# A change to a kernel

A Trainium2 kernel in raw Bass. Each change is traced through the code before it is run; then its result is given, and at the end why.

## The inputs

The reference program's inputs, by name, type and shape:

~~~text
r_dense_features: float32 [512, 128]
ids: int32 [512, 26]
tbl_0: float32 [1250, 128]
tbl_1: float32 [1000, 128]
tbl_2: float32 [1250, 128]
tbl_3: float32 [1250, 128]
tbl_4: float32 [12500, 128]
tbl_5: float32 [1250, 128]
tbl_6: float32 [125000, 128]
tbl_7: float32 [1000, 128]
tbl_8: float32 [12500, 128]
tbl_9: float32 [1250, 128]
tbl_10: float32 [1250, 128]
tbl_11: float32 [1250, 128]
tbl_12: float32 [12500, 128]
tbl_13: float32 [1000, 128]
tbl_14: float32 [12500, 128]
tbl_15: float32 [12500, 128]
tbl_16: float32 [1000, 128]
tbl_17: float32 [12500, 128]
tbl_18: float32 [1250, 128]
tbl_19: float32 [1000, 128]
tbl_20: float32 [1250, 128]
tbl_21: float32 [1000, 128]
tbl_22: float32 [12500, 128]
tbl_23: float32 [1000, 128]
tbl_24: float32 [1250, 128]
tbl_25: float32 [1000, 128]
W_top1: float32 [607, 512]
b_top1: float32 [512]
W_top2: float32 [512, 256]
b_top2: float32 [256]
W_top3: float32 [256, 1]
~~~

## The kernel

This version passes the check below. Lines that stand in the diff are not repeated here, as marked.

~~~python
from contextlib import ExitStack
import numpy as np
import concourse.bass as bass
from concourse import mybir
F32 = mybir.dt.float32
F32R = mybir.dt.float32r
I32 = mybir.dt.int32
ALU = mybir.AluOpType
ACT = mybir.ActivationFunctionType
TABLES = 26
FEATURES = TABLES + 1
# ... lines 12 to 30 stand in the diff
            for i in range(PAIR_PARTS):
                c = 4 * i + k
                if g >= FEATURES or c >= COLUMNS:
                    yield 32 * k + g, i, None, False
                elif c + 1 <= g <= c + 13:
                    yield 32 * k + g, i, (c, g), False
                elif c + COLUMNS < FEATURES and g != c + COLUMNS:
                    yield 32 * k + g, i, (min(g, c + COLUMNS), max(g, c + COLUMNS)), True
                else:
                    yield 32 * k + g, i, None, False
def pieces():
    whole = [(n * BLOCK, BLOCK) for n in range(7)]
    return whole + [(7 * BLOCK, UNIT), (7 * BLOCK + UNIT, UNIT)]
PIECES = pieces()
# ... lines 45 to 51 stand in the diff
    tiles, units, blocks = batch // P, batch // UNIT, batch // BLOCK
    tile_blocks, quads = P // BLOCK, BLOCK // 4
# ... lines 54 to 63 stand in the diff
        def psum(name, shape):
# ... lines 65 to 76 stand in the diff
        w_pairs_sb = sbuf("w_pairs_sb", [P, PAIR_PARTS, hidden1])
        w_dense_sb = sbuf("w_dense_sb", [P, 2, hidden1])
        w_dense_sum = sbuf("w_dense_sum", [P, hidden1])
        w2_sb = sbuf("w2_sb", [P, n1, hidden2])
        columns_sb = sbuf("columns_sb", [P, n1 + n2 + n2])
        b1_sb, b2_sb, w3_sb = columns_sb[:, 0:n1], columns_sb[:, n1:n1 + n2], columns_sb[:, n1 + n2:n1 + 2 * n2]
        hidden1_t = sbuf("hidden1_t", [P, n1, P])
# ... lines 84 to 112 stand in the diff
        layer1_done, layer1_out = sem("layer1_done"), sem("layer1_out")
        layer2_done, layer2_out, layer2_out_dve = sem("layer2_done"), sem("layer2_out"), sem("layer2_out_dve")
# ... lines 115 to 122 stand in the diff
        def turned_at(what):
# ... lines 124 to 130 stand in the diff
            count = len(range(k, COLUMNS, 4))
            first, size = PIECES[n]
            b, nq = first % P + j, size // 4
            at = 2 * COLUMNS * (j % 2)
            src = gram_ps[32 * j:32 * j + FEATURES, n % 2, 0:nq, at:at + 2 * COLUMNS].rearrange("p q (h c) -> p q h c", h=2)
            src = src[:, :, :, k:k + 4 * (count - 1) + 1:4].rearrange("p q h i -> p h i q")
# ... lines 137 to 144 stand in the diff
        spare = [gram_ps[:, n, h * (quads // 2):h * (quads // 2) + 2, :].rearrange("p q c -> p (q c)")
                 for n in range(2) for h in range(2)]
# ... lines 147 to 167 stand in the diff
                sp.dma_start(w2_sb[:, :, :], w2.rearrange("(c p) n -> p c n", p=P)).then_inc(weights_in, 16)
                for t in range(tiles - 2):
                    sp.wait_ge(y_out, t + 1)
                    sp.dma_start(y_line[:, t * P:(t + 1) * P], y_row[0:1, t * P:(t + 1) * P]).then_inc(y_stored, 16)
                sp.wait_ge(y_out, tiles)
                sp.dma_start(y_line[:, (tiles - 2) * P:], y_row[0:1, (tiles - 2) * P:]).then_inc(y_stored, 16)
                sp.wait_ge(y_stored, 16 * (tiles - 1))
# ... lines 175 to 206 stand in the diff
                    if u // 2 >= RING:
# ... lines 208 to 277 stand in the diff
                    act.wait_ge(gram_done, n + 1)
                    for j in ((0,) if n == 7 else (0, 1)):
                        for k in range(4):
                            last = act.copy(*pair_block(n, j, k))
                    last.then_inc(pairs_act, 1)
                def layer1_relu(t, at):
                    for m in range(n1):
                        if t < tiles - 1:
                            act.wait_ge(layer1_done, (t + 1) * n1)
                        else:
                            act.wait_ge(layer1_done, t * n1 + m + 1)
                        nc.scalar.activation(hidden1_t[:, m, :], at[m], ACT.Relu, bias=b1_sb[:, m:m + 1]).then_inc(layer1_out, 1)
                def layer2_relu(t, at, parts=range(n2)):
                    act.wait_ge(layer2_done, t + 1)
                    for m in parts:
                        nc.scalar.activation(hidden2_t[:, t % 2, m, :], at[m], ACT.Relu, bias=b2_sb[:, m:m + 1]).then_inc(layer2_out, 1)
                def results(t, at):
# ... lines 295 to 326 stand in the diff
                pairs_of_act(7)
                pairs_of_act(8)
                layer2_relu(2, layer2_at)
                results(2, layer3_at)
                layer1_relu(tiles - 1, last_layer1_at)
                layer2_relu(tiles - 1, last_layer2_at, range(n2 - 1))
                results(tiles - 1, last_layer3_at)
            @block.vector
            def _(dve):
# ... lines 336 to 372 stand in the diff
                    place_whole(n)
                dve.wait_ge(weights_in, 16 * n_weight_loads)
                nc.vector.tensor_tensor(w_dense_sum[:, :], w_dense_sb[:, 0, :], w_dense_sb[:, 1, :], ALU.add).then_inc(w_dense_summed, 1)
                dve.wait_ge(whole_made, n_hot)
                def pairs_of_dve(n):
                    dve.wait_ge(gram_done, n + 1)
                    for j in ((1, 2, 3) if n == 7 else (2, 3)):
                        for k in range(4):
                            last = nc.vector.tensor_copy(*pair_block(n, j, k))
                    last.then_inc(pairs_dve, 1)
                def fold(n):
                    dve.wait_ge(pairs_act, n + 1)
                    dve.wait_ge(pairs_dve, n + 1)
                    first, size = PIECES[n]
                    b = first % P
                    both = pairs[:, first // P % 2, :, :, b:b + size]
                    late = late_sb[:, :].rearrange("p (i o) -> p i o", o=1).broadcast_to([P, PAIR_PARTS, size])
                    nc.vector.copy_predicated(both[:, 0], late, both[:, 1]).then_inc(folded, 1)
                pairs_of_dve(0)
                fold(0)
# ... lines 393 to 410 stand in the diff
                pairs_of_dve(8)
                fold(7)
                fold(8)
                dve.wait_ge(layer2_done, tiles)
                nc.vector.tensor_scalar(hidden2_t[:, (tiles - 1) % 2, n2 - 1, :], last_layer2_at[n2 - 1], b2_sb[:, n2 - 1:n2], 0.0,
                                        ALU.add, ALU.max).then_inc(layer2_out_dve, 1)
            @block.tensor
            def _(pe):
                def bank_free(what):
                    if turn_of(what) >= 2:
                        pe.wait_ge(placed, turn_of(what) - 1)
                def turn_unit(u):
                    bank_free(u)
                    pe.wait_ge(rows_in[u], 16 * GROUPS)
                    for m in range(GROUPS):
                        out = turned_unit(u)[:, :, m * TOGETHER:(m + 1) * TOGETHER].rearrange("p b s -> p s b")
# ... lines 427 to 437 stand in the diff
                    of = first // BLOCK
                    pe.wait_ge(whole_placed, of + 1)
                    pe.wait_ge(last_placed, 1)
                    pe.wait_ge(placed, turn_of((first + size) // UNIT - 1) + 1)
                    if n < 2:
                        pe.wait_ge(whole_made, n_hot - 1 + n)
                    else:
                        pe.wait_ge(pairs_act, n - 1)
                        pe.wait_ge(pairs_dve, n - 1)
                    for q in range(size // 4):
                        for h in range(2):
                            b = ring_at(of) + first % BLOCK + q * 4 + 2 * h
                            last = nc.tensor.matmul(gram_ps[64 * h:64 * h + SLOTS + FEATURES, n % 2, q, 0:4 * COLUMNS],
                                                    flat_features[:, b * SLOTS:b * SLOTS + SLOTS + FEATURES],
                                                    features_t[:, b:b + 2, 0:2 * COLUMNS], start=True, stop=True)
                    last.then_inc(gram_done, 1)
                def layer1_dense(t, m, at):
                    nc.tensor.matmul(at[m], w_dense_sum[:, m * P:(m + 1) * P], whole_t[:, 0, t * P:(t + 1) * P], start=True, stop=False)
                def layer1_pairs(t, m, at):
                    pe.wait_ge(folded, pieces_through((t + 1) * P))
                    for i in range(PAIR_PARTS):
                        last = nc.tensor.matmul(at[m], w_pairs_sb[:, i, m * P:(m + 1) * P], pairs[:, t % 2, 0, i, :],
                                                start=False, stop=(i == PAIR_PARTS - 1))
                    last.then_inc(layer1_done, 1)
                def layer1(t, parts):
                    if t >= 1:
                        pe.wait_ge(layer1_out, t * n1)
                    for m in parts:
                        layer1_dense(t, m, layer1_at)
                        layer1_pairs(t, m, layer1_at)
                def layer2(t, at):
                    pe.wait_ge(layer1_out, (t + 1) * n1)
                    if t >= 1:
                        pe.wait_ge(y_out, t)
                    for m in range(n2):
                        for i in range(n1):
                            last = nc.tensor.matmul(at[m], w2_sb[:, i, m * P:(m + 1) * P],
                                                    hidden1_t[:, i, :], start=(i == 0), stop=(i == n1 - 1))
                    last.then_inc(layer2_done, 1)
                def layer3(t, at, of_act=n2):
                    pe.wait_ge(layer2_out, t * n2 + of_act)
                    for i in range(n2):
                        last = nc.tensor.matmul(at, w3_sb[:, i:i + 1], hidden2_t[:, t % 2, i, :], start=(i == 0), stop=(i == n2 - 1))
                    last.then_inc(layer3_done, 1)
                pe.wait_ge(ident_made, 1)
# ... lines 483 to 553 stand in the diff
                for m in range(n1):
                    layer1_pairs(tiles - 1, m, last_layer1_at)
                for i in range(n1):
                    pe.wait_ge(layer1_out, (tiles - 1) * n1 + i + 1)
                    for m in range(n2):
                        last = nc.tensor.matmul(last_layer2_at[m], w2_sb[:, i, m * P:(m + 1) * P],
                                                hidden1_t[:, i, :], start=(i == 0), stop=(i == n1 - 1))
                last.then_inc(layer2_done, 1)
                pe.wait_ge(layer2_out_dve, 1)
                layer3(tiles - 1, last_layer3_at, of_act=n2 - 1)
def kernel(**inputs):
    import numpy as _np
    import concourse.bacc as _bacc
    from concourse import mybir as _mybir
    from concourse.bass_utils import run_bass_kernel_spmd as _run
    nc = _bacc.Bacc("TRN2", target_bir_lowering=False, num_devices=1)
    arrays = {}
    def give(name, a):
        a = _np.ascontiguousarray(a)
        arrays[f"in_{name}"] = a
        return nc.dram_tensor(f"in_{name}", a.shape, _mybir.dt.from_np(a.dtype), kind="ExternalInput").ap()
    w1 = _np.asarray(inputs["W_top1"])
    dim = inputs["r_dense_features"].shape[1]
    pair_row = {}
    for a in range(FEATURES):
        for b in range(a + 1, FEATURES):
            pair_row[a, b] = dim + len(pair_row)
    w_pairs = _np.zeros((128, PAIR_PARTS, w1.shape[1]), w1.dtype)
    late_rows = _np.zeros((128, PAIR_PARTS), _np.int32)
    for p, i, pair, late in pair_places():
        late_rows[p, i] = late
        if pair is not None:
            w_pairs[p, i] = w1[pair_row[tuple(sorted(FEATURE_OF[s] for s in pair))]]
    w_dense = _np.stack([w1[:dim], w1[dim + len(pair_row):]])
    columns = _np.concatenate([_np.asarray(inputs[n]).reshape(-1, 128).T for n in ("b_top1", "b_top2", "W_top3")], axis=1)
# ... lines 589 to 610 stand in the diff
        give("w2", inputs["W_top2"]),
        give("columns", columns),
        give("late_rows", late_rows),
    ]
    y = nc.dram_tensor("y", (inputs["ids"].shape[0], 1), _mybir.dt.float32, kind="ExternalOutput").ap()
    dlrm_program(nc, *args, y)
    r = _run(nc, [arrays], core_ids=[0])
    return r.results[0]["y"]
~~~

## The check

Each version is built for the chip and then run in the instruction-level simulator with its race detector on. The run must end, and the outputs must be finite and agree with the reference within bounds. A version can fail by a data race, a semaphore race, a deadlock, NaN or inf, wrong values, a read of memory that it has not written, or a refusal by the build. The simulator fills memory that was never written with NaN and refuses most reads of bytes that still belong to an earlier tile. The race detector takes semaphore waits and drains, with what follows from them, as order. Queue order serves between TensorE's matmuls and transposes, except in the row-tile case below; on another engine it does not order a compute instruction's write after an earlier compute instruction's read, whatever the distance. It also counts as data races, when nothing orders them, two engines on one PSUM bank and 32-partition quadrant, reads included; two matmuls from different row tiles of one tiling mode into one bank and quadrant; and two Pool instructions in which different Q7 cores both read or both write the same 16 partitions, the cores being counted from each operand's start partition. A wait on an engine's compute instruction covers its earlier compute instructions. Most reads of SBUF or PSUM bytes last written under another tensor's name are refused, padding included.

## Change 1, to the kernel above

~~~diff
--- before.py
+++ after.py
@@ -12,19 +12,24 @@
 SLOTS = 32
 COLUMNS = 14
 PAIR_PARTS = 4
-HOT = (1, 7, 13, 16, 19, 21, 23, 25)
-HOT_PARTS = 8
+HOT = (0, 1, 7, 13, 16, 19, 21, 23, 25)
+HOT_PARTS = (10, 8, 8, 8, 8, 8, 8, 8, 8)
+STEPS = ((0, 8, 2),) + tuple((n, 0, 8) for n in range(len(HOT)))
+STEP_PARTS = 8
 GATHERED = tuple(i for i in range(TABLES) if i not in HOT)
 UNIT, BLOCK = 32, 64
 TOGETHER = 4
 GROUPS = len(GATHERED) // TOGETHER
-REST = len(GATHERED) - TOGETHER * GROUPS
-GATHERS = 2 * GROUPS + 1
+UNITS_PER_TILE = 4
+GATHERS = UNITS_PER_TILE * GROUPS + 1
 RING = 3
-TURN_EARLY = {2: ("r0",), 3: (0,), 4: (1,), 5: ("r1", 2), 6: (3,), 7: ("r2", 4)}
+TURN_EARLY = {3: ("r0",), 4: (0,), 5: (1,), 6: (2,), 7: (3, "r1"), 8: (4,), 9: (5,)}
+EARLY = {2: ("r0",), 3: (0,), 4: (1,), 5: ("r1", 2), 6: (3,), 7: ("r2", 4)}
 EARLY = sum(len(w) for w in TURN_EARLY.values())
 WARM = 36
-FEATURE_OF = (0, *(1 + i for i in HOT), *(1 + i for i in GATHERED))
+FEATURE_OF = (0, *(1 + i for i in HOT[:-1]), 1 + GATHERED[-1], 1 + HOT[-1], *(1 + i for i in GATHERED[:-1]))
+LAST_HOT = len(HOT) + 1
+REST_SLOT = len(HOT)
 def pair_places():
     for k in range(4):
         for g in range(SLOTS):
@@ -45,7 +50,9 @@
 def pieces_through(sample):
     return sum(first + count <= sample for first, count in PIECES)
 def turn_of(what):
-    return 3 * int(what[1:]) if isinstance(what, str) else 3 * (what // 2) + 1 + what % 2
+    if isinstance(what, str):
+        return (UNITS_PER_TILE + 1) * int(what[1:])
+    return (UNITS_PER_TILE + 1) * (what // UNITS_PER_TILE) + 1 + what % UNITS_PER_TILE
 def dlrm_program(nc, ids, gathered_tables, hot_ids, hot_tables, dense, w_dense, w_pairs, w2, columns, late_rows, y):
     batch, dim = dense.shape
     P = 128
@@ -54,10 +61,11 @@
     hidden1, hidden2 = w_pairs.shape[2], w2.shape[1]
     n1, n2 = hidden1 // P, hidden2 // P
     n_hot = len(HOT)
-    ring, table_ring, ids_ring = 2 * HOT_PARTS, 3, 4
-    hot_list = [(n, c) for n in range(n_hot) for c in range(HOT_PARTS)]
+    table_ring, ids_ring = 3, 4
+    n_steps = len(STEPS)
+    hot_list = [(n, c) for n, (of, first, count) in enumerate(STEPS) for c in range(count)]
     act_share = [i for i, (n, c) in enumerate(hot_list) if c == 5]
-    assert GROUPS == 4 and REST * BLOCK == P and hidden1 == 512 and 1 + n_hot + len(GATHERED) == FEATURES
+    assert GROUPS == 4 and len(GATHERED) % TOGETHER == 1 and hidden1 == 512 and 1 + n_hot + len(GATHERED) == FEATURES
     with ExitStack() as ctx:
         def sbuf(name, shape, dt=F32):
             return ctx.enter_context(nc.sbuf_tensor(name, shape, dt))
@@ -65,12 +73,12 @@
             return ctx.enter_context(nc.psum_tensor(name, shape, F32))
         def sem(name):
             return ctx.enter_context(nc.semaphore(name))
-        ids_sb = sbuf("ids_sb", [P, blocks + 1, GATHERS], I32)
-        row_at = sbuf("row_at", [P, blocks, GATHERS], I32)
+        ids_sb = sbuf("ids_sb", [P, tiles + 1, GATHERS], I32)
+        row_at = sbuf("row_at", [P, tiles, GATHERS], I32)
         rows = sbuf("rows", [P, units, GROUPS, dim])
-        rest_rows = sbuf("rest_rows", [P, blocks, dim])
+        rest_rows = sbuf("rest_rows", [P, tiles, dim])
         dense_rows = sbuf("dense_rows", [P, tiles, dim])
-        whole_t = sbuf("whole_t", [P, 1 + n_hot, batch])
+        whole_t = sbuf("whole_t", [P, 2 + n_hot, batch])
         features_t = sbuf("features_t", [P, RING * BLOCK, SLOTS])
         pairs = sbuf("pairs", [P, 2, 2, PAIR_PARTS, P])
         late_sb = sbuf("late_sb", [P, PAIR_PARTS], I32)
@@ -84,29 +92,29 @@
         hidden2_t = sbuf("hidden2_t", [P, 2, n2, P])
         y_row = sbuf("y_row", [1, batch])
         ident = sbuf("ident", [P, P])
-        row_ids = sbuf("row_ids", [P, HOT_PARTS])
+        row_ids = sbuf("row_ids", [P, 2, max(HOT_PARTS)])
         hot_ids_sb = sbuf("hot_ids_sb", [P, ids_ring, batch], I32)
-        table_sb = sbuf("table_sb", [P, table_ring, HOT_PARTS * dim])
-        table_hi = sbuf("table_hi", [P, 3, HOT_PARTS * dim], F32R)
-        table_lo = sbuf("table_lo", [P, 3, HOT_PARTS * dim], F32R)
+        table_sb = sbuf("table_sb", [P, table_ring, STEP_PARTS * dim])
+        table_hi = sbuf("table_hi", [P, 3, STEP_PARTS * dim], F32R)
+        table_lo = sbuf("table_lo", [P, 3, STEP_PARTS * dim], F32R)
         distance = sbuf("distance", [P, 2, batch])
-        one_hot = sbuf("one_hot", [P, ring, batch], F32R)
+        one_hot = sbuf("one_hot", [P, 2, STEP_PARTS, batch], F32R)
         turn_ps = psum("turn_ps", [P, 2, 512])
         gram_ps = psum("gram_ps", [P, 2, quads, 2 * SLOTS])
         layer1_ps = psum("layer1_ps", [P, 512])
         layer2_ps = psum("layer2_ps", [P, 512])
         ids_in, dense_in, rows_found = sem("ids_in"), sem("dense_in"), sem("rows_found")
         hot_ids_in = [sem(f"hot_ids_in{n}") for n in range(n_hot)]
-        hot_in, half_in = [sem(f"hot_in{n}") for n in range(n_hot)], sem("half_in")
+        hot_in = [sem(f"hot_in{n}") for n in range(n_steps)]
         weights_in = sem("weights_in")
         w_dense_summed, start_zeroed = sem("w_dense_summed"), sem("start_zeroed")
         ident_zeroed, ident_made, row_ids_made = sem("ident_zeroed"), sem("ident_made"), sem("row_ids_made")
         hi_made, hi_banked, lo_made, distance_made = sem("hi_made"), sem("hi_banked"), sem("lo_made"), sem("distance_made")
         one_hot_dve, one_hot_act = sem("one_hot_dve"), sem("one_hot_act")
-        table_used, whole_made = sem("table_used"), sem("whole_made")
+        step_used, whole_made = sem("step_used"), sem("whole_made")
         dense_copied = sem("dense_copied")
         rows_in = [sem(f"rows_in{u}") for u in range(units)]
-        rest_in = [sem(f"rest_in{n}") for n in range(blocks)]
+        rest_in = [sem(f"rest_in{t}") for t in range(tiles)]
         turned, placed = sem("turned"), sem("placed")
         whole_placed, last_placed = sem("whole_placed"), sem("last_placed")
         gram_done, pairs_act, pairs_dve, folded = sem("gram_done"), sem("pairs_act"), sem("pairs_dve"), sem("folded")
@@ -115,8 +123,7 @@
         layer3_done, y_out, y_stored = sem("layer3_done"), sem("y_out"), sem("y_stored")
         n_weight_loads = 5
         slots = features_t[:, :, :].rearrange("p b s -> p s b")
-        first_gathered = 1 + n_hot
-        first_rest = first_gathered + TOGETHER * GROUPS
+        first_gathered = 2 + n_hot
         def ring_at(n):
             return n % RING * BLOCK
         flat_features = features_t[:, :, :].rearrange("p b s -> p (b s)")
@@ -124,7 +131,7 @@
             return turn_ps[:, turn_of(what) % 2, :]
         def unit_columns(u):
             at = ring_at(u // 2) + u % 2 * UNIT
-            return features_t[:, at:at + UNIT, first_gathered:first_rest]
+            return features_t[:, at:at + UNIT, first_gathered:FEATURES]
         def turned_unit(u):
             return turned_at(u).rearrange("p (b s) -> p b s", s=TOGETHER * GROUPS)
         def pair_block(n, j, k):
@@ -137,8 +144,24 @@
             return pairs[32 * k:32 * k + FEATURES, first // P % 2, :, 0:count, b:b + 4 * (nq - 1) + 1:4], src
         def hot_bank(n):
             return gram_ps[:, n % 2, 0:quads // 2, :].rearrange("p q c -> p (q c)")
-        half_banks = [layer1_ps[:, :], layer2_ps[:, :], gram_ps[:, 0, quads // 2:, :].rearrange("p q c -> p (q c)")]
-        half = HOT_PARTS * dim // 2
+        banks = [layer1_ps[:, :], layer2_ps[:, :], gram_ps[:, 0, quads // 2:, :].rearrange("p q c -> p (q c)")]
+        banked = [(n, c, min(count - c, 4)) for n, (of, first, count) in enumerate(STEPS) for c in range(0, count, 4)]
+        def banked_before(n):
+            return len([at for at in banked if at[0] < n])
+        def columns_of(c, count):
+            return slice(c * dim, (c + count) * dim)
+        def row_id(n, c):
+            of, first, count = STEPS[n]
+            return row_ids[:, int(HOT_PARTS[of] != STEP_PARTS), first + c:first + c + 1]
+        def last_of_table(n):
+            return n + 1 == n_steps or STEPS[n + 1][0] != STEPS[n][0]
+        def whole_slot(of):
+            return LAST_HOT if of == n_hot - 1 else 1 + of
+        def one_hot_at(i):
+            n, c = hot_list[i]
+            return one_hot[:, n % 2, c, :]
+        def parts_made(n, of_act):
+            return len([i for i, (m, c) in enumerate(hot_list) if m < n and (i in act_share) == of_act])
         layer1_at = [layer1_ps[:, m * P:(m + 1) * P] for m in range(n1)]
         layer2_at = [layer2_ps[:, m * P:(m + 1) * P] for m in range(n2)]
         layer3_at = layer2_ps[0:1, n2 * P:(n2 + 1) * P]
@@ -147,21 +170,26 @@
         last_layer1_at = [layer1_ps[:, 0:P], turn_ps[:, 0, 0:P], turn_ps[:, 1, 0:P], spare[3]]
         last_layer2_at = [spare[1], spare[2]]
         last_layer3_at = spare[0][0:1, :]
+        def table_of(n):
+            of, first, count = STEPS[n]
+            at = (sum(HOT_PARTS[:of]) + first) * dim
+            return hot_tables[:, at:at + count * dim]
         y_line = y.rearrange("(o b) c -> o (b c)", o=1)
         with nc.Block() as block:
             @block.sync
             def _(sp):
                 sp.dma_start(ids_sb[:, :, :], ids).then_inc(ids_in, 16)
-                for n in range(n_hot):
-                    if n >= ids_ring:
-                        sp.wait_ge(one_hot_dve, (HOT_PARTS - 1) * (n - ids_ring + 1))
-                        sp.wait_ge(one_hot_act, n - ids_ring + 1)
-                    sp.dma_start(hot_ids_sb[:, n % ids_ring, :], hot_ids[n:n + 1, :].broadcast_to([P, batch])).then_inc(hot_ids_in[n], 16)
+                for n, (of, first, count) in enumerate(STEPS):
+                    if of != STEPS[n - 1][0] or n == 0:
+                        if of >= ids_ring:
+                            sp.wait_ge(one_hot_dve, parts_made(n - ids_ring + 1, False))
+                            sp.wait_ge(one_hot_act, parts_made(n - ids_ring + 1, True))
+                        sp.dma_start(hot_ids_sb[:, of % ids_ring, :], hot_ids[of:of + 1, :].broadcast_to([P, batch])).then_inc(hot_ids_in[of], 16)
                     if n >= table_ring:
-                        sp.wait_ge(lo_made, 2 * (n - table_ring + 1))
-                    if n > 0:
-                        sp.dma_start(table_sb[:, n % table_ring, :], hot_tables[:, n, :]).then_inc(hot_in[n], 16)
-                    if n == 1:
+                        sp.wait_ge(lo_made, banked_before(n - table_ring + 1))
+                    if n >= 2:
+                        sp.dma_start(table_sb[:, n % table_ring, :], table_of(n)).then_inc(hot_in[n], 16)
+                    if n == 2:
                         sp.dma_start(dense_rows[:, :, :], dense.rearrange("(t p) d -> p t d", p=P)).then_inc(dense_in, 16)
                 sp.dma_start(w_dense_sb[:, :, :], w_dense.rearrange("c p n -> p c n")).then_inc(weights_in, 16)
                 sp.dma_start(w_pairs_sb[:, :, :], w_pairs).then_inc(weights_in, 16)
@@ -175,32 +203,33 @@
             @block.gpsimd
             def _(pool):
                 nc.gpsimd.memset(ident[:, :], 0.0).then_inc(ident_zeroed, 1)
-                nc.gpsimd.iota(row_ids[:, :], pattern=[[1, HOT_PARTS]], base=0, channel_multiplier=HOT_PARTS,
-                               allow_small_or_imprecise_dtypes=True).then_inc(row_ids_made, 1)
+                for kind, parts in enumerate((STEP_PARTS, max(HOT_PARTS))):
+                    nc.gpsimd.iota(row_ids[:, kind, 0:parts], pattern=[[1, parts]], base=0, channel_multiplier=parts,
+                                   allow_small_or_imprecise_dtypes=True).then_inc(row_ids_made, 1)
                 pool.wait_ge(ident_zeroed, 1)
                 nc.gpsimd.affine_select(out=ident[:, :], in_=ident[:, :], compare_op=ALU.not_equal, fill=1.0,
                                         base=0, pattern=[[-1, P]], channel_multiplier=1).then_inc(ident_made, 1)
                 pool.wait_ge(rows_found, 1)
-                for n in range(blocks):
-                    pool.indirect_dma_start(rest_rows[:, n, :], None, gathered_tables,
-                                            bass.IndirectOffsetOnAxis(ap=row_at[:, n, GATHERS - 1:GATHERS], axis=0)
-                                            ).then_inc(rest_in[n], 16)
-                    for h in range(2):
+                for t in range(tiles):
+                    pool.indirect_dma_start(rest_rows[:, t, :], None, gathered_tables,
+                                            bass.IndirectOffsetOnAxis(ap=row_at[:, t, GATHERS - 1:GATHERS], axis=0)
+                                            ).then_inc(rest_in[t], 16)
+                    for h in range(UNITS_PER_TILE):
                         for m in range(GROUPS):
                             at = h * GROUPS + m
-                            pool.indirect_dma_start(rows[:, 2 * n + h, m, :], None, gathered_tables,
-                                                    bass.IndirectOffsetOnAxis(ap=row_at[:, n, at:at + 1], axis=0)
-                                                    ).then_inc(rows_in[2 * n + h], 16)
+                            pool.indirect_dma_start(rows[:, UNITS_PER_TILE * t + h, m, :], None, gathered_tables,
+                                                    bass.IndirectOffsetOnAxis(ap=row_at[:, t, at:at + 1], axis=0)
+                                                    ).then_inc(rows_in[UNITS_PER_TILE * t + h], 16)
             @block.scalar
             def _(act):
-                act.dma_start(table_sb[:, 0, 0:half], hot_tables[:, 0, 0:half]).then_inc(hot_in[0], 16)
-                act.dma_start(table_sb[:, 0, half:], hot_tables[:, 0, half:]).then_inc(half_in, 16)
+                act.dma_start(table_sb[:, 0, 0:STEPS[0][2] * dim], table_of(0)).then_inc(hot_in[0], 16)
+                act.dma_start(table_sb[:, 1, :], table_of(1)).then_inc(hot_in[1], 16)
                 act.dma_start(columns_sb[:, :], columns).then_inc(weights_in, 16)
                 act.dma_start(late_sb[:, :], late_rows).then_inc(weights_in, 16)
                 def wait_turned(what):
                     for n, early in TURN_EARLY.items():
                         if what in early:
-                            act.wait_ge(table_used, n + 1)
+                            act.wait_ge(step_used, n + 1)
                     if turn_of(what) >= EARLY:
                         act.wait_ge(turned, turn_of(what) - EARLY + 1)
                 def place_unit(u):
@@ -208,70 +237,64 @@
                         act.wait_ge(gram_done, u // 2 - RING + 1)
                     wait_turned(u)
                     act.copy(unit_columns(u), turned_unit(u)).then_inc(placed, 1)
-                def place_rest(n):
-                    if n >= RING:
-                        act.wait_ge(gram_done, n - RING + 1)
-                    wait_turned(f"r{n}")
-                    at = ring_at(n)
-                    act.copy(slots[:, first_rest:FEATURES, at:at + BLOCK],
-                             turned_at(f"r{n}")[:, 0:P].rearrange("p (s b) -> p s b", b=BLOCK)).then_inc(placed, 1)
+                def place_rest(t):
+                    wait_turned(f"r{t}")
+                    act.copy(whole_t[:, REST_SLOT, t * P:(t + 1) * P], turned_at(f"r{t}")[:, 0:P]).then_inc(placed, 1)
                 def place(what):
                     if isinstance(what, int):
                         place_unit(what)
                     else:
                         place_rest(int(what[1:]))
-                def one_hot_part(i):
-                    n, c = hot_list[i]
-                    at = act_share.index(i)
-                    act.wait_ge(hot_ids_in[n], 16)
+                def one_hot_part(n):
+                    of, at = STEPS[n][0], n - 1
+                    i = act_share[at]
+                    act.wait_ge(hot_ids_in[of], 16)
                     if at >= 2:
                         act.wait_ge(one_hot_act, at - 1)
-                    nc.scalar.activation(distance[:, at % 2, :], hot_ids_sb[:, n % ids_ring, :], ACT.Abs, scale=-1.0,
-                                         bias=row_ids[:, c:c + 1]).then_inc(distance_made, 1)
+                    nc.scalar.activation(distance[:, at % 2, :], hot_ids_sb[:, of % ids_ring, :], ACT.Abs, scale=-1.0,
+                                         bias=row_id(*hot_list[i])).then_inc(distance_made, 1)
                     if n >= 2:
-                        act.wait_ge(table_used, n - 1)
+                        act.wait_ge(step_used, n - 1)
                     act.wait_ge(distance_made, at + 1)
-                    nc.scalar.activation(one_hot[:, i % ring, :], distance[:, at % 2, :], ACT.Relu, scale=-1.0,
+                    nc.scalar.activation(one_hot_at(i), distance[:, at % 2, :], ACT.Relu, scale=-1.0,
                                          bias=1.0).then_inc(one_hot_act, 1)
                 def high_part(n):
                     act.wait_ge(hot_in[n], 16)
                     if n >= 3:
-                        act.wait_ge(table_used, n - 2)
-                    for h in range(2):
-                        own = slice(h * half, (h + 1) * half)
-                        if n == 0:
-                            if h == 1:
-                                act.wait_ge(half_in, 16)
-                            nc.scalar.activation(table_hi[:, n % 3, own], table_sb[:, n % table_ring, own], ACT.Copy).then_inc(hi_made, 1)
-                        elif h == 0:
-                            nc.scalar.activation(table_hi[:, n % 3, :], table_sb[:, n % table_ring, :], ACT.Copy).then_inc(hi_made, 2)
-                        at = 2 * n + h
-                        if at >= 3:
-                            act.wait_ge(lo_made, at - 2)
-                        act.wait_ge(hi_made, at + 1)
-                        nc.scalar.activation(half_banks[at % 3], table_hi[:, n % 3, own].bitcast(F32), ACT.Copy).then_inc(hi_banked, 1)
+                        act.wait_ge(step_used, n - 2)
+                    own = columns_of(0, STEPS[n][2])
+                    nc.scalar.activation(table_hi[:, n % 3, own], table_sb[:, n % table_ring, own], ACT.Copy).then_inc(hi_made, 1)
+                    for at, (step, c, count) in enumerate(banked):
+                        if step == n:
+                            if at >= 3:
+                                act.wait_ge(lo_made, at - 2)
+                            act.wait_ge(hi_made, n + 1)
+                            nc.scalar.activation(banks[at % 3][:, 0:count * dim], table_hi[:, n % 3, columns_of(c, count)].bitcast(F32),
+                                                 ACT.Copy).then_inc(hi_banked, 1)
                 def copy_whole(n):
-                    act.wait_ge(table_used, n + 1)
-                    if n == n_hot - 1:
+                    of = STEPS[n][0]
+                    act.wait_ge(step_used, n + 1)
+                    if of == n_hot - 1:
                         act.wait_ge(start_zeroed, 1)
-                        act.copy(features_t[:, 0:RING * BLOCK, n + 1], hot_bank(n)[:, 0:RING * BLOCK]).then_inc(last_placed, 1)
-                    nc.scalar.activation(whole_t[:, n + 1, :], hot_bank(n), ACT.Copy).then_inc(whole_made, 1)
+                        act.copy(features_t[:, 0:RING * BLOCK, LAST_HOT], hot_bank(of)[:, 0:RING * BLOCK]).then_inc(last_placed, 1)
+                    nc.scalar.activation(whole_t[:, whole_slot(of), :], hot_bank(of), ACT.Copy).then_inc(whole_made, 1)
                 high_part(0)
                 high_part(1)
-                act.wait_ge(row_ids_made, 1)
-                for n in range(n_hot):
-                    one_hot_part(act_share[n])
-                    if n == 2:
-                        act.wait_ge(table_used, 2)
+                act.wait_ge(row_ids_made, 2)
+                one_hot_part(1)
+                high_part(2)
+                for n in range(2, n_steps):
+                    one_hot_part(n)
+                    if n == 3:
+                        act.wait_ge(step_used, 3)
                         nc.scalar.activation(whole_t[:, 0, :], turn_ps[:, 0, :], ACT.Copy).then_inc(dense_copied, 1)
-                    if n >= 1:
-                        copy_whole(n - 1)
-                    if n + 2 < n_hot:
-                        high_part(n + 2)
+                    copy_whole(n - 1)
+                    if n + 1 < n_steps:
+                        high_part(n + 1)
                     for what in TURN_EARLY.get(n - 1, ()):
                         place(what)
-                copy_whole(n_hot - 1)
-                for what in TURN_EARLY.get(n_hot - 1, ()):
+                copy_whole(n_steps - 1)
+                for what in TURN_EARLY.get(n_steps - 1, ()):
                     place(what)
                 act.wait_ge(weights_in, 16 * n_weight_loads)
                 def pairs_of_act(n):
@@ -295,32 +318,28 @@
                     act.wait_ge(layer3_done, t + 1)
                     nc.scalar.activation(y_row[0:1, t * P:(t + 1) * P], at, ACT.Copy).then_inc(y_out, 1)
                 pairs_of_act(0)
-                place_unit(5)
+                place_unit(6)
                 pairs_of_act(1)
-                place_rest(3)
-                place_unit(6)
                 place_unit(7)
                 pairs_of_act(2)
-                place_rest(4)
-                pairs_of_act(3)
+                place_rest(2)
                 place_unit(8)
                 place_unit(9)
+                pairs_of_act(3)
                 layer1_relu(0, layer1_at)
+                place_unit(10)
                 pairs_of_act(4)
-                place_rest(5)
-                place_unit(10)
                 layer2_relu(0, layer2_at)
                 place_unit(11)
+                place_rest(3)
                 results(0, layer3_at)
                 layer1_relu(1, layer1_at)
                 pairs_of_act(5)
-                place_rest(6)
                 place_unit(12)
                 layer2_relu(1, layer2_at)
                 results(1, layer3_at)
                 place_unit(13)
                 pairs_of_act(6)
-                place_rest(7)
                 place_unit(14)
                 layer1_relu(2, layer1_at)
                 place_unit(15)
@@ -336,37 +355,39 @@
                 nc.vector.memset(features_t[:, :, FEATURES:SLOTS], 0.0).then_inc(start_zeroed, 1)
                 nc.vector.memset(pairs[:, :, :, :, :], 0.0).then_inc(start_zeroed, 1)
                 dve.wait_ge(ids_in, 16)
-                starts = ids_sb[:, blocks:, :].broadcast_to([P, blocks, GATHERS])
-                nc.vector.tensor_tensor(row_at[:, :, :], ids_sb[:, 0:blocks, :], starts, ALU.add).then_inc(rows_found, 1)
-                dve.wait_ge(row_ids_made, 1)
+                starts = ids_sb[:, tiles:, :].broadcast_to([P, tiles, GATHERS])
+                nc.vector.tensor_tensor(row_at[:, :, :], ids_sb[:, 0:tiles, :], starts, ALU.add).then_inc(rows_found, 1)
+                dve.wait_ge(row_ids_made, 2)
                 def place_whole(n):
-                    count = n_hot if n < RING else 1 + n_hot
+                    count = LAST_HOT if n < RING else 1 + LAST_HOT
                     if n >= RING:
                         dve.wait_ge(gram_done, n - RING + 1)
+                    dve.wait_ge(placed, turn_of(f"r{n // tile_blocks}") + 1)
                     at = ring_at(n)
                     nc.vector.tensor_copy(slots[:, 0:count, at:at + BLOCK],
                                           whole_t[:, 0:count, n * BLOCK:(n + 1) * BLOCK]).then_inc(whole_placed, 1)
-                def low_half(n, h):
-                    own = slice(h * half, (h + 1) * half)
-                    at = 2 * n + h
-                    dve.wait_ge(hi_banked, at + 1)
-                    nc.vector.tensor_tensor(table_lo[:, n % 3, own], table_sb[:, n % table_ring, own],
-                                            half_banks[at % 3], ALU.subtract).then_inc(lo_made, 1)
+                def low_part(n):
+                    for at, (step, c, count) in enumerate(banked):
+                        if step == n:
+                            own = columns_of(c, count)
+                            dve.wait_ge(hi_banked, at + 1)
+                            nc.vector.tensor_tensor(table_lo[:, n % 3, own], table_sb[:, n % table_ring, own],
+                                                    banks[at % 3][:, 0:count * dim], ALU.subtract).then_inc(lo_made, 1)
                 for i, (n, c) in enumerate(hot_list):
-                    if n == 0 and c == 4:
-                        low_half(0, 0)
-                    if n == 0 and c == 6:
-                        low_half(0, 1)
+                    of = STEPS[n][0]
                     if c == 0:
-                        dve.wait_ge(hot_ids_in[n], 16)
+                        dve.wait_ge(hot_ids_in[of], 16)
                         if n >= 2:
-                            dve.wait_ge(table_used, n - 1)
+                            dve.wait_ge(step_used, n - 1)
                     if i not in act_share:
-                        nc.vector.tensor_scalar(one_hot[:, i % ring, :], hot_ids_sb[:, n % ids_ring, :], row_ids[:, c:c + 1],
+                        nc.vector.tensor_scalar(one_hot_at(i), hot_ids_sb[:, of % ids_ring, :], row_id(n, c),
                                                 None, ALU.is_equal).then_inc(one_hot_dve, 1)
-                    if c == (4 if n > 0 else 7) and n + 1 < n_hot:
-                        low_half(n + 1, 0)
-                        low_half(n + 1, 1)
+                    if n == 0 and c == 1:
+                        low_part(0)
+                    if c == 4 and n == 1:
+                        low_part(1)
+                    if c == (7 if n == 1 else 4) and n + 1 < n_steps:
+                        low_part(n + 1)
                 dve.wait_ge(dense_copied, 1)
                 dve.wait_ge(whole_made, n_hot - 1)
                 for n in range(RING):
@@ -393,18 +414,18 @@
                 place_whole(3)
                 pairs_of_dve(1)
                 fold(1)
-                place_whole(4)
                 pairs_of_dve(2)
                 fold(2)
+                place_whole(4)
                 place_whole(5)
                 pairs_of_dve(3)
                 fold(3)
-                place_whole(6)
                 pairs_of_dve(4)
                 fold(4)
-                place_whole(7)
                 pairs_of_dve(5)
                 fold(5)
+                place_whole(6)
+                place_whole(7)
                 pairs_of_dve(6)
                 fold(6)
                 pairs_of_dve(7)
@@ -427,11 +448,11 @@
                         last = nc.tensor.transpose(out, rows[:, u, m, :], ident[:, :])
                     if turn_of(u) >= EARLY:
                         last.then_inc(turned, 1)
-                def turn_rest(n):
-                    bank_free(f"r{n}")
-                    pe.wait_ge(rest_in[n], 16)
-                    last = nc.tensor.transpose(turned_at(f"r{n}")[:, 0:P], rest_rows[:, n, :], ident[:, :])
-                    if turn_of(f"r{n}") >= EARLY:
+                def turn_rest(t):
+                    bank_free(f"r{t}")
+                    pe.wait_ge(rest_in[t], 16)
+                    last = nc.tensor.transpose(turned_at(f"r{t}")[:, 0:P], rest_rows[:, t, :], ident[:, :])
+                    if turn_of(f"r{t}") >= EARLY:
                         last.then_inc(turned, 1)
                 def products(n):
                     first, size = PIECES[n]
@@ -483,71 +504,70 @@
                 for _ in range(WARM):
                     nc.tensor.transpose(turn_ps[:, 1, 0:P], ident[:, :], ident[:, :])
                 for i, (n, c) in enumerate(hot_list):
-                    if c == 0 and n == 1:
+                    of, first, count = STEPS[n]
+                    if c == 0 and n == 2:
                         pe.wait_ge(dense_in, 16)
                         for t in range(tiles):
                             nc.tensor.transpose(turn_ps[:, 0, t * P:(t + 1) * P], dense_rows[:, t, :], ident[:, :])
-                    if c == HOT_PARTS - 2 and n in TURN_EARLY:
+                    if c == STEP_PARTS - 2 and n in TURN_EARLY:
                         pe.wait_ge(dense_copied, 1)
                         for what in TURN_EARLY[n]:
                             if isinstance(what, int):
                                 turn_unit(what)
                             else:
                                 turn_rest(int(what[1:]))
-                    if c == 0 and n >= 2:
-                        pe.wait_ge(whole_made, n - 1)
-                    if c % (HOT_PARTS // 2) == 0:
-                        at = 2 * n + c // (HOT_PARTS // 2)
-                        pe.wait_ge(hi_made, at + 1)
-                        pe.wait_ge(lo_made, at + 1)
+                    if c == 0 and of >= 2:
+                        pe.wait_ge(whole_made, of - 1)
+                    if c == 0:
+                        pe.wait_ge(hi_made, n + 1)
+                    if c % 4 == 0:
+                        pe.wait_ge(lo_made, banked.index((n, c, min(count - c, 4))) + 1)
                     if i in act_share:
                         pe.wait_ge(one_hot_act, act_share.index(i) + 1)
                     else:
                         pe.wait_ge(one_hot_dve, i + 1 - len([a for a in act_share if a < i]))
-                    nc.tensor.matmul(hot_bank(n), table_hi[:, n % 3, c * dim:(c + 1) * dim],
-                                     one_hot[:, i % ring, :], start=(c == 0), stop=False)
-                    last = nc.tensor.matmul(hot_bank(n), table_lo[:, n % 3, c * dim:(c + 1) * dim],
-                                            one_hot[:, i % ring, :], start=False, stop=(c == HOT_PARTS - 1))
-                    if c == HOT_PARTS - 1:
-                        last.then_inc(table_used, 1)
+                    own = columns_of(c, 1)
+                    begins, ends = n == 0 or of != STEPS[n - 1][0], last_of_table(n)
+                    nc.tensor.matmul(hot_bank(of), table_hi[:, n % 3, own], one_hot_at(i),
+                                     start=(begins and c == 0), stop=False)
+                    last = nc.tensor.matmul(hot_bank(of), table_lo[:, n % 3, own], one_hot_at(i),
+                                            start=False, stop=(ends and c == count - 1))
+                    if c == count - 1:
+                        last.then_inc(step_used, 1)
                 products(0)
-                turn_unit(5)
+                turn_unit(6)
                 products(1)
-                turn_rest(3)
-                turn_unit(6)
+                turn_unit(7)
                 products(2)
-                turn_unit(7)
-                turn_rest(4)
+                turn_rest(2)
+                turn_unit(8)
+                pe.wait_ge(w_dense_summed, 1)
+                layer1(0, (0, 1))
                 products(3)
-                pe.wait_ge(w_dense_summed, 1)
-                turn_unit(8)
-                layer1(0, (0, 1))
                 turn_unit(9)
                 layer1(0, (2, 3))
+                turn_unit(10)
                 products(4)
-                turn_rest(5)
-                turn_unit(10)
                 layer2(0, layer2_at)
                 layer1(1, (0, 1))
                 turn_unit(11)
+                turn_rest(3)
                 layer3(0, layer3_at)
                 layer1(1, (2, 3))
                 products(5)
-                turn_rest(6)
                 turn_unit(12)
                 layer2(1, layer2_at)
                 layer1(2, (0,))
                 layer3(1, layer3_at)
                 turn_unit(13)
-                layer1(2, (1,))
+                layer1(2, (1, 2))
                 products(6)
-                turn_rest(7)
+                layer1(2, (3,))
                 turn_unit(14)
-                layer1(2, (2, 3))
                 products(7)
+                layer2(2, layer2_at)
                 turn_unit(15)
                 products(8)
-                layer2(2, layer2_at)
                 layer3(2, layer3_at)
                 for m in range(n1):
                     layer1_dense(tiles - 1, m, last_layer1_at)
@@ -589,22 +609,24 @@
     tables = [_np.asarray(inputs[f"tbl_{i}"]) for i in range(TABLES)]
     ids = _np.asarray(inputs["ids"])
     four = TOGETHER * GROUPS
-    by_unit = ids[:, list(GATHERED[:four])].reshape(-1, 2, UNIT, GROUPS, TOGETHER).transpose(4, 2, 0, 1, 3).reshape(128, -1, 2 * GROUPS)
-    by_block = ids[:, list(GATHERED[four:])].reshape(-1, BLOCK, REST).transpose(2, 1, 0).reshape(128, -1, 1)
+    by_unit = ids[:, list(GATHERED[:four])].reshape(-1, UNITS_PER_TILE, UNIT, GROUPS, TOGETHER)
+    by_unit = by_unit.transpose(4, 2, 0, 1, 3).reshape(128, -1, UNITS_PER_TILE * GROUPS)
+    by_tile = ids[:, GATHERED[four]].reshape(-1, 128).T[:, :, None]
     starts = _np.cumsum([0] + [tables[i].shape[0] for i in GATHERED])[:-1].astype(_np.int32)
-    unit_starts = _np.repeat(starts[:four].reshape(GROUPS, TOGETHER).T, UNIT, axis=0)
-    block_starts = _np.repeat(starts[four:], BLOCK)[:, None]
-    table_starts = _np.concatenate([unit_starts, unit_starts, block_starts], axis=1)
-    gather_ids = _np.concatenate([by_unit, by_block], axis=2)
-    hot_tables = _np.zeros((len(HOT), 128 * HOT_PARTS, dim), w1.dtype)
-    for n, i in enumerate(HOT):
-        hot_tables[n, :tables[i].shape[0]] = tables[i]
-    hot_tables = hot_tables.reshape(len(HOT), 128, -1).transpose(1, 0, 2)
+    unit_starts = _np.tile(_np.repeat(starts[:four].reshape(GROUPS, TOGETHER).T, UNIT, axis=0), UNITS_PER_TILE)
+    tile_starts = _np.full((128, 1), starts[four])
+    table_starts = _np.concatenate([unit_starts, tile_starts], axis=1)
+    gather_ids = _np.concatenate([by_unit, by_tile], axis=2)
+    hot_tables = []
+    for i, parts in zip(HOT, HOT_PARTS):
+        padded = _np.zeros((128 * parts, dim), w1.dtype)
+        padded[:tables[i].shape[0]] = tables[i]
+        hot_tables.append(padded.reshape(128, parts * dim))
     args = [
         give("ids", _np.concatenate([gather_ids, table_starts[:, None]], axis=1)),
         give("gathered_tables", _np.concatenate([tables[i] for i in GATHERED])),
         give("hot_ids", ids.T[list(HOT)]),
-        give("hot_tables", hot_tables),
+        give("hot_tables", _np.concatenate(hot_tables, axis=1)),
         give("dense", inputs["r_dense_features"]),
         give("w_dense", w_dense),
         give("w_pairs", w_pairs),
~~~

### Trace

1. Diff inventory, in order.
 - Constants: nine HOT tables; `HOT_PARTS` becomes a tuple (10, 8, ...); `STEPS` has ten entries; 17 tables are gathered; turn order and slot map change.
 - `turn_of`: five turns per tile.
 - SBUF: ids, rest rows, `whole_t` (11 slots), `row_ids`, tables, `one_hot`. Semaphores: `step_used` replaces `table_used`, `half_in` goes, `rest_in` is per tile.
 - Helpers: `banks`, `banked`, `row_id`, `whole_slot`, `one_hot_at`, `parts_made`, `table_of`.
 - SP and ACT loads, Pool iotas and gathers.
 - ACT: `place_rest` into `whole_t`, `high_part` per step, `copy_whole` per table, new tail order.
 - DVE: `place_whole` gains a `placed` wait; `low_part`.
 - PE: hot loop per step, new tail order. Host: ids and tables repacked.

2. Sizes. `PIECES` covers 512 samples: tiles = 4, units = 16, blocks = 8; `STEP_PARTS * dim` = 1024. `whole_t` grows by 4096 bytes per partition and `rest_rows` shrinks by 2048. The total goes from about 197.8 kB to about 199.9 kB, against about 208 KiB. There is room.

3. Do the slots agree? Slots 0 to 8 are dense plus eight hot tables, 9 is `REST_SLOT`, 10 is `LAST_HOT`, and 11 to 26 are the sixteen gathered. `FEATURE_OF` lists 1 + 8 + 1 + 1 + 16 = 27 in that order. `whole_slot(8)` is 10, and `by_tile` uses `GATHERED[16]`, the same table as `GATHERED[-1]`. `place_whole` copies slots 0 to 9 for n < 3, and ACT puts slot 10 there itself. The map is consistent. The second assignment of `EARLY` replaces the dict by 8.

4. One-hot row numbers. Table 0 is padded to 1280 rows as `(128, 10 * dim)`, so row = 10p + c. `row_id` picks kind 1, whose iota has multiplier 10; step 0 takes c = 8, 9 and step 1 takes c = 0 to 7. Both DVE and ACT wait for `row_ids_made` 2. Other tables use kind 0, multiplier 8. Values agree, and the accumulation starts only at step 0 c = 0 and stops at step 1 c = 7, through `begins` and `ends`.

5. Can the hot phase lock? `banked` gives step 0 index 0, and step n indices 2n-1 and 2n.
 - First trips: `high_part(0)` and `high_part(1)` bank indices 0, 1, 2 without a lo wait. DVE does `low_part(0)` after two one-hots and `low_part(1)` at step 1 c = 4. `high_part(2)` waits lo_made 1 and 2, which those supply. DVE then does `low_part(2)` at c = 7.
 - Middle, n = 6: `high_part(7)` waits step_used 5 and lo_made 11 and 12; `low_part(6)` has brought lo_made to 13 during step 5. It closes.
 - Early turns: at step 7, unit 3 (turn 4) waits placed 3, r1 (turn 5) waits placed 4. Unit 2 is placed in ACT's iteration 7 after step_used 7, which step 6 gives. At step 9, unit 5 waits placed 6, and r1 is placed in iteration 8. No cycle.

6. Reuse in the hot phase. `one_hot[n % 2]` is rewritten after step_used n-1, meaning steps 0 to n-2 are done. `table_hi` waits step_used n-2. `table_lo` for n+1 is written after DVE's step_used n-1 wait, so step n-2 has finished with that slot. `table_sb` reload waits `banked_before(n - 2)`. The hot-id ring waits both parts counts through step n-4, the last user of that table's ids. All covered.

7. Hot PSUM banks. `quads` = 16, so `gram_ps[:, n]` is 16 * 64 * 4 = 4096 bytes, two banks; `hot_bank(of)` is the first of them for `of % 2`. During the hot loop, PE waits `whole_made >= of - 1`, which says table of-2 has been copied out. For of = 8 that is 7 copies, tables 0 to 6, and table 6 used the same bank. Fine.

8. Does `products(0)` respect the last hot bank? Formerly tables 0 to 7 existed: the last sat in index 1, and table 6 in index 0. The waits `whole_made >= n_hot - 1 + n` gave 7 for piece 0 (index 0 free) and 8 for piece 1 (index 1 free). Now n_hot = 9: the last table, 8, sits in `8 % 2` = 0, and table 7 in index 1. Piece 0 writes `gram_ps[..., n % 2, q, ...]` with n = 0, starting at q = 0 in the very bank of table 8, and waits whole_made >= 8, meaning tables 0 to 7 only.

9. Could another wait of `products(0)` close it? ACT's last copy runs: wait step_used 10; `act.copy(features_t[..., LAST_HOT], ...)` with last_placed 1; then `nc.scalar.activation(whole_t[:, whole_slot(of), :], hot_bank(of), ...)`, which raises whole_made to 9.
 - `last_placed >= 1` covers the first reader and nothing after it.
 - `placed >= 3` is met by r0, 0, 1, placed in iterations 4 to 6.
 - `whole_placed >= 1` comes from `place_whole(0)`, which DVE runs after whole_made 8 and placed 1. DVE's `wait_ge(whole_made, n_hot)` stands after the three `place_whole` calls, and even that increment is not something PE waits on at piece 0.
 - PE's own earlier instructions wait at most placed 6, before the last copy.
 So the ACT read of 512 columns and the PE matmuls into the same bank, in all quadrants (outputs start at partitions 0 and 64, 59 rows each), are unordered. The Trainium skill on PSUM says two engines on one bank and quadrant at once collide, and that ordering must be by semaphore. The read and write also share the same bytes, so slot 10 of later blocks might be spoiled too.

10. Piece 1 writes index 1 and waits whole_made 9, more than it needs. The parity of the two waits has simply swapped sides.

11. Tail order. Turns 8 to 19 are 6, 7, r2, 8, 9, 10, 11, r3, 12 to 15 on both PE and ACT. `place_whole(4)` waits placed 11, given by r2 right after `pairs_of_act(2)`; `place_whole(6)` waits placed 16, given by r3 before `results(0)`. `products(6)` waits placed 18, supplied by unit 13 before `pairs_of_act(6)`. `layer1_relu(0)` needs the four parts, which PE issues before turn 10. No lock there.

12. Weighing: layout, values, space and progress hold up. The one fault is the unordered PE write of `products(0)` against ACT's `whole_t` copy of table 8, present on every schedule because no semaphore chain links them. The forecast is a data race reported by the detector.

Verdict before the run: it fails with a data race (chance of passing: 4 in 100).

### Result

The version failed with a data race.

~~~text
PsumBankConflict: PSUM bank conflict (core 0): PE WRITE(gram_ps) and the earlier Activation READ(gram_ps) both use PSUM bank 2, partitions 0-31, and nothing orders them: the earlier instruction is Activation instruction #69 and engine PE is only synchronized with Activation instructions through #68.
Prior Instruction I-486 : ACT Activation out=[dt.float32@whole_t_set+5120:[[5632, 128], [1, 512]]] in=[dt.float32@gram_ps_set:[[2048, 128], [1, 512]], 0, 1, 0] func=ActivationFunctionType.Copy  update:S[whole_made]++1
Current Instruction I-1273 :  PE Matmult wait:S[whole_made]>=8 out=[dt.float32@gram_ps_set:[[2048, 59], [1, 56]]] in=[dt.float32@features_t_set:[[6144, 128], [32, 2], [1, 28]], dt.float32@features_t_set:[[6144, 128], [1, 59]]] start_tensor_calc=True stop_tensor_calc=True tile_size=(128, 64) tile_position=(0, 0) 
~~~

## Trying a fix

Steps 8 and 9 found it: PE matmul I-1273 of `products(0)` waits for `whole_made` 8, while ACT's I-486, instruction #69, reads table 8 from bank 2 and raises it to 9. PE is synchronized only through #68. Both early pieces need `n_hot`.

~~~diff
--- before.py
+++ after.py
@@ -462,5 +462,5 @@
                     pe.wait_ge(placed, turn_of((first + size) // UNIT - 1) + 1)
                     if n < 2:
-                        pe.wait_ge(whole_made, n_hot - 1 + n)
+                        pe.wait_ge(whole_made, n_hot)
                     else:
                         pe.wait_ge(pairs_act, n - 1)
~~~

The count of 9 is raised by the very read that collided, so `products(0)` now follows it, and `products(1)` follows the copy of table 7 as well. ACT's last copy needs `step_used` 10 and `start_zeroed`, neither of which depends on a product, so no cycle arises. No space is added. The remaining risk is a second fault in the reordered tail that this one hid; a recount of its turns and banks found none. Chance of passing: 90 in 100.

The patched version passed the check.

The pass confirms that ordering `products(0)` after the last copy removes the conflict and that the reordered tail hides no second fault here; it was not run on a chip. "Both early pieces need `n_hot`" is false: `products(1)` needs 8, and its wait was 9 already. The patch cures: the overlap of piece 0 with that copy, which it ends, was the fault itself. Raising `last_placed` after both reads would serve too.

## Why change 1 failed

The deciding rule is the detector's and that of the Trainium skill's PSUM page: two engines on one bank and quadrant need a semaphore between them. With eight tables the last stood in index 1, so the staggered thresholds fitted both banks. By that page a chip is exposed too, with `PSUM_COLLISION` and wrong reads if the accesses overlap; the matmul could also overwrite values not yet copied.

The trace in hindsight. The trace's forecast was right, and by the real cause. Steps 8 and 9 decided it, and step 10 rightly saw that the needs of the two pieces had swapped.

Step 11 is false in "the four parts, which PE issues before turn 10": turn 10 is r2, which precedes `layer1(0, (0, 1))`. The parts come before `turn_unit(10)`, whose turn is 13. Its finding of no lock stands.

Recounted and sound: lo_made 13 in step 5, the turns 8 to 19 and placed 11, 16 and 18 in step 11. The patched version changes only the wait of piece 0, from 8 to 9, so its pass settles for the simulator the doubts on slots, space and progress.

To carry over. When the count of items that take turns in PSUM banks changes, recompute which bank the last item occupies and whether each fixed semaphore threshold still covers the last reader of the bank about to be overwritten. A semaphore raised by the first of two readers does not cover the second.
